# A change to a kernel

A Trainium2 kernel in raw Bass. Each change is traced through the code before it is run; then its result is given, and at the end why.

## The inputs

The reference program's inputs, by name, type and shape:

~~~text
x: float32 [4, 512, 256]
ctx_1024: float32 [4, 512, 256]
itok_BxS2_4_31999: int32 [4, 512]
ctxb_2048x64: float32 [4, 512, 64]
mask_1xS2_bf0: bool [1, 512]
L0_xattn_m_norm_w: float32 [256]
L0_xattn_in_proj_w: float32 [256, 1288]
L0_xattn_conv_w: float32 [768, 4]
L0_xattn_conv_b: float32 [768]
L0_xattn_dt_bias: float32 [8]
L0_xattn_A_log: float32 [8]
L0_xattn_D_skip: float32 [8]
L0_xattn_gnorm_w: float32 [512]
L0_xattn_out_proj_w: float32 [512, 256]
L0_xattn_ca_ln_w: float32 [256]
L0_xattn_ca_ln_b: float32 [256]
L0_xattn_Wq: float32 [256, 256]
L0_xattn_Wk: float32 [256, 256]
L0_xattn_Wv: float32 [256, 256]
L0_xattn_Wo: float32 [256, 256]
L1_xattn_W_q: float32 [256, 128]
L1_xattn_W_k: float32 [256, 128]
L1_xattn_W_v: float32 [256, 128]
L1_xattn_W_o: float32 [128, 256]
L1_xattn_w1: float32 [256, 256]
L1_xattn_b1: float32 [256]
L1_xattn_w2: float32 [256, 256]
L1_xattn_b2: float32 [256]
L2_xattn_q_norm_g: float32 [256]
L2_xattn_q_norm_b: float32 [256]
L2_xattn_kv_norm_g: float32 [256]
L2_xattn_kv_norm_b: float32 [256]
L2_xattn_Wq: float32 [256, 256]
L2_xattn_Wk: float32 [256, 256]
L2_xattn_Wv: float32 [256, 256]
L2_xattn_Wo: float32 [256, 256]
L2_xattn_bo: float32 [256]
L3_xattn_A: float32 [64, 64]
L3_xattn_Bmat: float32 [256, 64]
L3_xattn_Cmat: float32 [64, 256]
L3_xattn_W_in: float32 [256, 256]
L3_xattn_b_in: float32 [256]
L3_xattn_W_qkv: float32 [768, 256]
L3_xattn_b_qkv: float32 [768]
L3_xattn_W_o: float32 [256, 256]
L3_xattn_b_o: float32 [256]
L3_xattn_W_prog: float32 [256, 64]
L3_xattn_b_prog: float32 [256]
L3_xattn_g1: float32 [256]
L3_xattn_beta1: float32 [256]
L3_xattn_g2: float32 [256]
L3_xattn_beta2: float32 [256]
~~~

## The kernel

This version passes the check below. Parts that the changes do not touch are left out, as marked.

~~~python
from contextlib import ExitStack
import numpy as np
import concourse.bass as bass
from concourse import mybir
F32 = mybir.dt.float32
BF16 = mybir.dt.bfloat16
I32 = mybir.dt.int32
ALU = mybir.AluOpType
ACT = mybir.ActivationFunctionType
AX = mybir.AxisListType.X
P = 128
NB = 4
T = 512
D = 256
KD = D // P
NCH = T // P
NT = NB * NCH
# ... lines 18 to 24 left out
HM = 8
HP = DI // HM
XBC = DI + 2 * NST
XG = XBC // P
# ... lines 29 to 54 left out
FIRST_QUAD = [min(i for i, (g, _) in enumerate(QUADS) if g == G) for G in range(NS)]
OCTETS = [(G, w) for G, (c, li, b) in enumerate(STAGES) for w in range(LAYERS[li].quads // 2)]
OCTET_AT = {gw: o for o, gw in enumerate(OCTETS)}
# ... lines 58 to 68 left out
def pack_plan():
    sizes = [
        ("ident", P), ("neghalf", 1), ("inv512", 1),
        ("kvg2", KD), ("kvb2", KD), ("g31", KD), ("b31", KD), ("bk3", KD),
        ("mnorm", KD), ("gnorm", 4), ("convw", XG * CONV), ("convb", XG), ("dtb", HM), ("alog", HM), ("dskip", HM),
# ... lines 74 to 80 stand in the diff
        ("wq3", KD * 256), ("wo3", KD * 256), ("bq3", KD), ("bo3", 256),
        ("win3", KD * 256), ("bin3", KD), ("bmat3", KD * S3), ("g32", KD), ("b32", KD),
        ("at3", S3), ("cmat3", 256),
# ... lines 84 to 91 left out
CUTS = [0] + [PLAN[name][0] for name in ("wk0", "wv0", "inw", "wq0")] + [NPACK]
def after_steps(li):
    step = dict(rd=0, rdT=1, on=2, wo=2, add=3)
# ... lines 95 to 97 left out
    step.update(xT=tp + 1, q=tp + 1, qT=tp + 2, u_hT=tp + 2, u_u=tp + 2, u_out=tp + 3)
# ... lines 99 to 116 left out
def build(nc, x, ctx_in, probs, maskf, pack, kd, vd, out):
    with ExitStack() as stack:
        def sb(name, shape, dt=F32):
            return stack.enter_context(nc.sbuf_tensor(name, shape, dt))
        sems = {}
        def sem(name):
            if name not in sems:
                sems[name] = stack.enter_context(nc.semaphore(name))
            return sems[name]
        W = sb("W", [P, NPACK])
        def w(name, parts=None):
            a, n = PLAN[name]
            v = W[:, a:a + n]
            return v if parts is None else v.rearrange("p (k n) -> p k n", k=parts)
# ... lines 131 to 133 left out
        def wide(ap, n):
            return ap.unsqueeze(2).to_broadcast([P, ap.shape[1], n])
        RES = sb("RES", [P, NT, D])
        res_by_b = RES[:, :, :].rearrange("p (c b) d -> p c b d", b=NB)
        CX = sb("CX", [P, NT, D])
        UTraw = sb("UT", [P, (T + 1) * NB])
# ... lines 140 to 142 left out
        UT = UTraw[0:S3, :].rearrange("p (t b) -> p t b", b=NB)
# ... lines 144 to 149 left out
        negA = sb("negA", [P, HM])
# ... lines 151 to 184 left out
        XT = [(arena[:, 17920:18944] if b == 0 else CX[:, (b - 1) * NCH:b * NCH, :].rearrange("p a d -> p (a d)")
               ).rearrange("p (k t) -> p k t", k=KD) for b in range(NB)]
        dts = UTraw[:, 0:12 * NT * HM].rearrange("p (i a h) -> p i a h", i=12, a=NT)
        Hst = SSraw[:, :].rearrange("p (b n) -> p b n", b=NB)
        a2 = Carve(arena[:, rest:17920])
        class Room:
            def __init__(self, at, seg, i):
                self.y, self.y2, self.xdt, self.zt, self.xr, self.xw, uT = (at.take(DI) for _ in range(7))
                self.uT = uT.rearrange("p (k n) -> p k n", k=4)
                self.seg = seg.rearrange("p (h n) -> p h n", h=HM)
                self.BG = sb(f"BG{i}", [P, 2, P])
                self.st = sb(f"stm{i}", [P, 4])
# ... lines 197 to 203 stand in the diff
        Ks = [kroom.take(KD * T).rearrange("p (g t) -> p g t", g=KD) for _ in range(4)]
        Vs = [a3.take(NCH * D).rearrange("p (k n) -> p k n", k=NCH) for _ in range(4)]
# ... lines 206 to 218 left out
        ps = stack.enter_context(nc.psum_tensor("ps", [P, 8, 512], F32))
        bank = [[ps[:, 4 * s + i, :] for i in range(4)] for s in range(2)]
        psT = ps[:, 4, :]
# ... lines 222 to 227 stand in the diff
            b, at = divmod(k, NCH)
            return None if at == 0 else (b, 2 * (at - 1) + j)
        def number(bg):
            return bg[0] * XG + bg[1]
        def early_out(i):
            at = (ps[:, i // 2, :] if i < 8 else psT if i < 10 else psX[0])
            return at[:, i % 2 * D:i % 2 * D + D]
        warm = sb("warm", [P, 1])
# ... lines 236 to 250 left out
        def _(sp):
# ... lines 252 to 270 left out
            for k in range(NT):
                b, kt = divmod(k, NCH)
                sp.wait_ge(sem("c_dve"), k + 1)
# ... lines 274 to 301 left out
        def _(pool):
# ... lines 303 to 306 left out
            pool.memset(ones_b[:, :], 1.0).then_inc(sem("zeroed"), 1)
            for i in range(NF):
                ins = pool.memset(xpad[i][:, 0:CONV - 1], 0.0)
            ins.then_inc(sem("zeroed"), 1)
# ... lines 311 to 318 left out
            def sum_probs():
                pool.wait_ge(sem("pb_in"), 16)
                nc.gpsimd.tensor_tensor(pbs, pb[:, :, 0, :], pb[:, :, 1, :], ALU.add).then_inc(sem("mod_pb"), 1)
                for i in range(2, NCH):
                    pool.wait_ge(sem("mod_pb"), i - 1)
                    nc.gpsimd.tensor_tensor(pbs, pbs, pb[:, :, i, :], ALU.add).then_inc(sem("mod_pb"), 1)
            def gate_root(k):
# ... lines 326 to 329 left out
                nc.gpsimd.tensor_scalar(t[:, 1:2], t[:, 0:1], 1.0 / DI, 4.0 * EPS, ALU.mult, ALU.add).then_inc(sem("m2_ve"), 1)
# ... lines 331 to 338 left out
            for k in range(NT):
                if k + 2 < NT:
                    c_root(k + 2)
                if k % NCH == NCH - 1 and k + 1 < NT:
# ... lines 343 to 358 stand in the diff
                    norm("pre", 3, 0)
                    norm("pre", 4, 1)
# ... lines 361 to 365 left out
            pool.memset(UT[:, 0, :], 0.0).then_inc(sem("zeroed"), 1)
# ... lines 367 to 382 left out
        def _(act):
            act.wait_ge(sem("par_c"), 16)
            nc.scalar.activation(warm[:, :], col("bk3", 0), ACT.Identity)
            def ctx_ev(k):
                X, s = side[k % 2], k % 2
                act.wait_ge(sem("c_tpn"), k + 1)
# ... lines 389 to 405 left out
            def ctx_values(k):
                act.wait_ge(sem("c_proj"), 4 * k + 3)
                nc.scalar.copy(VS[k % 2][:, 0:384], side[k % 2][0][:, 0:384]).then_inc(sem("c_act"), 1)
            def keep_xT(b):
                act.wait_ge(sem("xt_tp"), 2 * b + 1)
                if b == 0:
                    act.wait_ge(sem("zeroed"), 2)
                nc.scalar.activation(XT[b][:, 0, :], item[0], ACT.Identity, scale=col("mnorm", 0)).then_inc(sem("xt_act"), 1)
            def keep_item(k, j):
# ... lines 415 to 420 left out
                g = f % XG
                nc.scalar.copy(xpad[f % NF][:, CONV - 1:], item[j])
                nc.scalar.activation(acc[f % NF], item[j], ACT.Identity, bias=col("convb", g),
                                     scale=col("convw", g * CONV + CONV - 1)).then_inc(sem("m_fa"), 1)
            def silu(k, j):
# ... lines 426 to 428 left out
                b, g = divmod(f, XG)
                act.wait_ge(sem("m_fc"), (f + 1) * (CONV - 1))
                if f == (NB - 1) * XG:
# ... lines 432 to 434 left out
            for k in range(NT):
# ... lines 436 to 438 left out
                    ctx_ev(k + 1)
                if k == 3:
# ... lines 441 to 449 stand in the diff
                    keep_item(k, 0)
                    keep_item(k, 1)
# ... lines 452 to 454 left out
                if k < NT - 1:
                    keep_item(k, 0)
# ... lines 457 to 464 stand in the diff
                    ins = nc.scalar.activation(first_xT_of[b][:, kk, :], first_bank(b)[:, kk * P:(kk + 1) * P], ACT.Identity,
                                               bias=col("lnb0", kk), scale=col("lng0", kk))
                ins.then_inc(sem("L0_xT"), 1)
            def first_qT(b):
                act.wait_ge(sem("L0_q"), b + 1)
# ... lines 470 to 476 stand in the diff
                r, X = rooms[k % 2], bank[k % 2]
                def intra_weights():
# ... lines 479 to 481 left out
                    for i in range(2):
                        ins = nc.scalar.activation(r.seg[:, 4 * i:4 * i + 4, :].rearrange("p g n -> p (g n)"), X[1 + i], ACT.Exp)
                    ins.then_inc(sem("m_E"), 1)
                if k < NT:
# ... lines 486 to 492 left out
                    nc.scalar.copy(r.BG[:, 0, :], X[0][:, 0:NST])
                    nc.scalar.copy(r.xr, X[3]).then_inc(sem("m_xr"), 1)
                    if k == 0:
                        intra_weights()
                        decays()
                if k:
# ... lines 499 to 501 left out
                    nc.scalar.copy(rooms[(k - 1) % 2].uT.rearrange("p k n -> p (k n)"), bank[(k - 1) % 2][1]).then_inc(sem("m_uT"), 1)
# ... lines 503 to 531 left out
            def keep_last_uT():
                act.wait_ge(sem("m_utp"), NT)
                act.wait_ge(sem("m_out"), NT - 2)
                nc.scalar.copy(rooms[(NT - 1) % 2].uT.rearrange("p k n -> p (k n)"), bank[(NT - 1) % 2][1]).then_inc(sem("m_uT"), 1)
# ... lines 536 to 542 left out
            def evac_xT(name, n, i, g=None, bias=None):
                act.wait_ge(sem(f"{name}_xtp"), n)
                src = psX[i]
                if g is None:
                    nc.scalar.copy(xT[i].rearrange("p k n -> p (k n)"), src[:, 0:D]).then_inc(sem(f"{name}_xT"), 1)
# ... lines 548 to 572 left out
            def chain_of(o, b):
# ... lines 574 to 606 left out
                nc.scalar.copy(UT[:, c * P + 1:(c + 1) * P + 1, b], psX[i][0:S3, 0:P]).then_inc(sem("u_out"), 1)
# ... lines 608 to 629 left out
            def keep_values(Q):
# ... lines 631 to 641 left out
                else:
                    nc.scalar.copy(ov[o % 2][:, q % 2 * P:(q % 2 + 1) * P], psT[:, 0:P]).then_inc(sem("u_cv"), 1)
# ... lines 644 to 678 left out
        def _(dve):
            def mask_parts():
                nc.vector.tensor_scalar(m_tmp[:, 0, :], m_row[:, :].bitcast(I32), -1e9, None, ALU.mult).then_inc(sem("mod_dve"), 1)
# ... lines 682 to 684 left out
                nc.vector.tensor_tensor(m_tmp[:, 1, :], m_tmp[:, 0, :], m_part[:, 0, :], ALU.subtract).then_inc(sem("mod_dve"), 1)
# ... lines 686 to 688 left out
                nc.vector.tensor_tensor(m_tmp[:, 2, :], m_tmp[:, 1, :], m_part[:, 1, :], ALU.subtract).then_inc(sem("mod_dve"), 1)
                dve.wait_ge(sem("mod_dve"), 5)
                nc.vector.tensor_copy(m_part[:, 2, :], m_tmp[:, 2, :]).then_inc(sem("mod_dve"), 1)
            def mod_rows():
                dve.wait_ge(sem("mod_mm"), 2)
                nc.vector.tensor_tensor(cm[S3:, :], item[0][S3:S3 + NB, 0:D], w("bprog3")[S3:S3 + NB, :],
                                        ALU.add).then_inc(sem("mod_dve"), 1)
            own = dict(stats=0, sums=0)
            def norm_stats(kind, n, i, src):
# ... lines 698 to 702 left out
                nc.vector.tensor_scalar(st[i][:, 8:9], st[i][:, 7:8], EPS, None, ALU.add).then_inc(sem(f"{kind}_ve"), 1)
            def norm_rows(kind, n, i, src, dst):
                dve.wait_ge(sem(f"{kind}_rs"), n)
                nc.vector.tensor_scalar(dst, src, st[i][:, 6:7], st[i][:, 9:10], ALU.subtract,
                                        ALU.mult).then_inc(sem(f"{kind}_nrm"), 1)
            def ctx_norm(k):
# ... lines 709 to 711 left out
                if k >= 2:
                    dve.wait_ge(sem("c_tpn"), k - 1)
# ... lines 714 to 722 left out
            def ctx_values(k):
# ... lines 724 to 726 left out
                dve.wait_ge(sem("c_act"), k + 1)
                if k == 0:
                    dve.wait_ge(sem("par_v"), 16)
                nc.vector.tensor_tensor(VS[s][:, 640:896], X[1][:, 256:512], w("bv3"), ALU.add).then_inc(sem("c_dve"), 1)
            def x_square(k):
# ... lines 732 to 739 left out
                if c == NCH - 1:
                    dve.wait_ge(sem("x_ss"), k + 1)
                    nc.vector.tensor_scalar(stx[:, 1, b, :], stx[:, 0, b, :], 1.0 / D, EPS, ALU.mult,
                                            ALU.add).then_inc(sem("x_ve"), 1)
# ... lines 744 to 748 left out
            def keep_xT(b):
                dve.wait_ge(sem("xt_tp"), 2 * b + 2)
                nc.vector.tensor_scalar(XT[b][:, 1, :], item[1], col("mnorm", 1), None, ALU.mult).then_inc(sem("xt_dve"), 1)
            def conv(k, j):
# ... lines 753 to 756 left out
                dve.wait_ge(sem("m_fa"), f + 1)
                for i in range(CONV - 1):
                    if i:
                        dve.wait_ge(sem("m_fc"), f * (CONV - 1) + i)
                    nc.vector.scalar_tensor_tensor(acc[f % NF], xpad[f % NF][:, i:i + T], col("convw", g * CONV + i),
                                                   acc[f % NF], ALU.mult, ALU.add).then_inc(sem("m_fc"), 1)
            def out_weights():
                dve.wait_ge(sem("par1"), 16)
                for k in range(4):
                    ins = nc.vector.tensor_scalar(w("outw", 4)[:, k, :], w("outw", 4)[:, k, :], col("gnorm", k), None, ALU.mult)
                ins.then_inc(sem("weights"), 1)
            def late_weights():
                dve.wait_ge(sem("par_late"), 16)
                nc.vector.tensor_scalar(at2[0:S3, 0:S3], W[0:S3, PLAN["at3"][0]:PLAN["at3"][0] + S3], 0.5, None, ALU.mult)
                nc.vector.tensor_scalar(bq3[:, :], w("bq3"), L3.scale, None, ALU.mult)
                nc.vector.tensor_scalar(half16q[:, :], w("half16"), L1.scale, None, ALU.mult)
                nc.vector.tensor_copy(cm[0:S3, :], W[0:S3, PLAN["cmat3"][0]:PLAN["cmat3"][0] + D]).then_inc(sem("weights"), 1)
            d = lambda k: dts[:, k, :, :]
            def time_steps(b):
                dve.wait_ge(sem("m_dt0"), b + 1)
                ins = nc.vector.tensor_tensor(dts[:, 0, b::NB, :], item[0][:, 0:NCH * HM].rearrange("p (c h) -> p c h", c=NCH),
                                              w("dtb").unsqueeze(1).to_broadcast([P, NCH, HM]), ALU.add)
# ... lines 779 to 815 stand in the diff
            ctx_norm(1)
            dve.wait_ge(sem("early_in"), 32)
            nc.vector.tensor_scalar(keep, keep.bitcast(I32), -1.0, 1.0, ALU.mult, ALU.add)
# ... lines 819 to 821 left out
            dve.wait_ge(sem("zeroed"), 2)
            for k in range(NT):
# ... lines 824 to 840 left out
                if k == NT - 2:
                    softplus_series()
# ... lines 843 to 848 stand in the diff
                if at == NCH - 1 and b + 1 < NB:
                    x_square(NCH * (b + 1) + at)
# ... lines 851 to 857 left out
                    out_weights()
            def first_stats(b):
# ... lines 860 to 865 stand in the diff
                if k == 1:
                    dve.wait_ge(sem("m_silu"), NB * XG)
                if k == NT // 2:
                    late_weights()
                if k == NT - 1:
                    first_rows(0)
                    first_rows(1)
                if k < NT:
                    dve.wait_ge(sem("m_xr"), k + 1)
                    nc.vector.tensor_tensor(r.BG[:, 1, :], X[0][:, P:2 * P], w("tri_le"), ALU.mult).then_inc(sem("m_M"), 1)
# ... lines 876 to 883 stand in the diff
                        dve.wait_ge(sem("m_intra"), k - 1)
                    nc.vector.tensor_tensor(hv(r.xdt), hv(r.xr), wide(dts[:, 10, k, :], HP), ALU.mult).then_inc(sem("m_xdt"), 1)
                    if k >= 2:
                        dve.wait_ge(sem("m_utp"), k - 1)
                    if c:
# ... lines 889 to 891 left out
                        nc.vector.tensor_tensor(hv(r.y), hv(X[1]), wide(dec[:, 0, k, :], HP), ALU.mult).then_inc(sem("m_y"), 1)
                    dve.wait_ge(sem("m_zt"), k + 1)
                    nc.vector.scalar_tensor_tensor(r.zt, r.zt, 1.0, X[3], ALU.add, ALU.mult).then_inc(sem("m_zs"), 1)
                    dve.wait_ge(sem("m_xD"), k + 1)
                    if c:
                        dve.wait_ge(sem("m_y"), Y_AT[k] + 1)
                        nc.vector.tensor_tensor(r.y, r.y, r.y2, ALU.add).then_inc(sem("m_y"), 1)
                if k:
                    dve.wait_ge(sem("m2_rs"), k)
                    dve.wait_ge(sem("m_out"), k)
                    nc.vector.scalar_tensor_tensor(RES[:, k - 1, :], bank[(k - 1) % 2][0][:, 0:D],
                                                   rooms[(k - 1) % 2].st[:, 2:3], RES[:, k - 1, :],
                                                   ALU.mult, ALU.add).then_inc(sem("m_x1"), 1)
# ... lines 905 to 909 left out
                if k < NT:
# ... lines 911 to 913 left out
                    nc.vector.tensor_tensor(r.y, r.y if c else r.y2, X[2], ALU.add).then_inc(sem("m_y"), 1)
                    dve.wait_ge(sem("m_y"), Y_AT[k + 1] - 1)
                    dve.wait_ge(sem("m_zs"), k + 1)
                    nc.vector.tensor_tensor(r.y, r.y, r.zt, ALU.mult).then_inc(sem("m_y"), 1)
                    if 0 < c < NCH - 1:
                        dve.wait_ge(sem("m_xw"), k + 1)
                        nc.vector.tensor_tensor(hv(r.xdt), hv(Hst[:, b, :]), wide(dec[:, 2, k, :], HP), ALU.mult).then_inc(sem("m_Hd"), 1)
# ... lines 921 to 927 left out
                    elif k < FT:
                        dve.wait_ge(sem("m_Hd"), k - NB + 1)
                        dve.wait_ge(sem("m_state"), k + 1)
                        nc.vector.tensor_tensor(Hst[:, b, :], r.xdt, X[3], ALU.add).then_inc(sem("m_H"), 1)
            q, X = rooms[(NT - 1) % 2], bank[(NT - 1) % 2]
            def last_sum():
                dve.wait_ge(sem("m2_rs"), NT)
                dve.wait_ge(sem("m_out"), NT)
                nc.vector.scalar_tensor_tensor(RES[:, NT - 1, :], X[0][:, 0:D], q.st[:, 2:3], RES[:, NT - 1, :],
                                               ALU.mult, ALU.add).then_inc(sem("m_x1"), 1)
# ... lines 938 to 945 left out
            def add(dst, src, other, name, n):
                nc.vector.tensor_tensor(dst, src, other, ALU.add).then_inc(sem(name), 1)
# ... lines 948 to 951 left out
            def chain_of(o, b):
# ... lines 953 to 959 left out
                nc.vector.reciprocal(rden[:, :], den[:, u0 % 32:u0 % 32 + 8]).then_inc(sem("rd"), 1)
# ... lines 961 to 967 left out
                else:
                    nc.vector.tensor_copy(rdw.rearrange("p (h n) -> p h n", h=8), wide(rden[:, :], 32)).then_inc(sem("rdw"), 1)
# ... lines 970 to 972 left out
                if l.dh == 16:
                    nc.vector.tensor_tensor(oT[i][:, wq, :], ov[o % 2][:, 0:P], X[:, D:D + P], ALU.mult).then_inc(sem("on"), 1)
                else:
                    nc.vector.tensor_tensor(oT[i][:, 0:2, :].rearrange("p a n -> p (a n)"), ov[o % 2], X[:, D:],
                                            ALU.mult).then_inc(sem("on"), 1)
# ... lines 978 to 994 left out
                if li == 2:
                    nc.vector.tensor_tensor(orows[i], X[:, D:2 * D], w("bo2"), ALU.add).then_inc(sem("L2_pre"), 1)
# ... lines 997 to 1005 left out
            def silu_step(c, j):
                n = c * P + j
                dve.wait_ge(sem("r_th"), n + 1)
                nc.vector.scalar_tensor_tensor(R2[0:S3, j + 1, :], th3[:, :], 1.0, psR[0:S3, NB * j:NB * (j + 1)],
                                               ALU.add, ALU.mult).then_inc(sem("r_r"), 1)
# ... lines 1011 to 1029 left out
            def keep_odd_values(Q):
# ... lines 1031 to 1036 left out
                nc.vector.scalar_tensor_tensor(ov[o % 2][:, 0:P], psT[:, 0:P], col("half16", 1), ov[o % 2][:, 0:P], ALU.mult,
                                               ALU.add).then_inc(sem("u_cv"), 1)
            def keep_turned(Q, a):
# ... lines 1040 to 1042 left out
                nc.vector.tensor_copy(PT[:, (4 * Q + a) % 8, :, :].rearrange("p k n -> p (k n)"),
                                      ps[:, a, :]).then_inc(sem("u_ev_dve"), 1)
# ... lines 1045 to 1071 left out
            nc.vector.tensor_scalar(R2[0:S3, 0, :], R2[0:S3, 0, :], 0.5, None, ALU.mult).then_inc(sem("e_half"), 1)
            for i in range((NCH - 1) * NB):
                dve.wait_ge(sem("o_mm"), (i | 1) + 1)
                nc.vector.tensor_tensor(RES[:, i, :], RES[:, i, :], early_out(i), ALU.add).then_inc(sem("o_row"), 1)
            dve.wait_ge(sem("e_r"), P)
            nc.vector.tensor_tensor(SS[0:S3, T - P:, :], R2[0:S3, 1:, :], UT[:, T - P + 1:, :], ALU.add).then_inc(sem("e_half"), 1)
            for b in range(NB):
                dve.wait_ge(sem("o_mm"), (NCH - 1) * NB + b + 1)
                row = RES[:, (NCH - 1) * NB + b, :]
                nc.vector.tensor_tensor(row, row, ps[:, b, 0:D], ALU.add).then_inc(sem("o_row"), 1)
        @block.tensor
        def _(pe):
            mm = nc.tensor.matmul
# ... lines 1085 to 1099 left out
            inw = w("inw", KD)
            def ctx_turn(k):
                X = side[k % 2]
                if k >= 2:
                    pe.wait_ge(sem("c_act"), k - 1)
# ... lines 1105 to 1108 left out
                turn(X[0][:, D:2 * D], cn[k % 2], KD).then_inc(sem("c_tpn"), 1)
            def ctx_keys(k):
                X, s = side[k % 2], k % 2
                pe.wait_ge(sem("c_ev"), k + 1)
                if k >= 2:
                    pe.wait_ge(sem("c_dve"), k - 1)
# ... lines 1115 to 1129 left out
            def items(k, j):
                b, at = divmod(k, NCH)
                if at == 0:
                    if k:
                        pe.wait_ge(sem("m_fa"), b * XG + j - 1)
# ... lines 1135 to 1147 left out
                else:
                    pe.wait_ge(sem("m_fa"), f - 1)
# ... lines 1150 to 1153 left out
                g = f % XG
                for kk in range(KD):
                    ins = mm(item[j], inw[:, kk, DI + g * P:DI + (g + 1) * P], XT[b][:, kk, :], start=kk == 0, stop=kk == KD - 1)
                ins.then_inc(sem("m_in"), 1)
            def time_steps(b):
                pe.wait_ge(sem("m_fa"), b * XG + 1)
                for c in range(NCH):
                    for kk in range(KD):
# ... lines 1162 to 1167 stand in the diff
                    ctx_turn(k + 1)
                if k == NT - 1:
# ... lines 1170 to 1175 stand in the diff
                if k < NT - 1:
                    items(k, 1)
                if k % NCH == 1:
                    time_steps(k // NCH)
                if k == 2:
                    pe.wait_ge(sem("m_fa"), 3)
                    pe.wait_ge(sem("mod_pb"), NCH - 1)
                    for b in range(NB):
                        ins = mm(item[0][0:S3, b:b + 1], pbs[:, b, :], w("inv512"), start=True, stop=True)
                    ins.then_inc(sem("mod_mm"), 1)
                if k == 3:
# ... lines 1187 to 1201 stand in the diff
            def first_q(b):
                pe.wait_ge(sem("L0_xT"), b + 1)
                proj_T(first_bank(b)[:, D:], "wq0", first_xT_of[b], L0.groups).then_inc(sem("L0_q"), 1)
            for k in range(NT):
                r, X = rooms[k % 2], bank[k % 2]
                if k == 1:
                    pe.wait_ge(sem("m_dec"), 1)
                    pe.wait_ge(sem("c_dve"), NT)
                    pe.wait_ge(sem("m_fa"), NB * XG)
                c, b = divmod(min(k, NT - 1), NB)
# ... lines 1212 to 1224 stand in the diff
                        pe.wait_ge(sem("m_silu"), XG * (k + 1))
                    for g in range(4):
                        nc.tensor.transpose(X[3][:, g * P:(g + 1) * P], xs[:, g, part], ident)
                    nc.tensor.transpose(X[0][:, 0:P], xs[:, 4, part], ident)
                    mm(X[0][:, P:2 * P], xs[:, 4, part], xs[:, 5, part], start=True, stop=True).then_inc(sem("m_rows"), 1)
# ... lines 1230 to 1234 left out
                if k < NT:
                    pe.wait_ge(sem("m_E"), k + 1)
                    if c:
                        pe.wait_ge(sem("m_H"), k - NB + 1)
                        mm(X[1], xs[:, 5, part], Hst[:, b, :], start=True, stop=True).then_inc(sem("m_z"), 1)
                if k > FT:
                    turn_last_rows()
                if k < NT:
                    pe.wait_ge(sem("m_xr"), k + 1)
                    for kk in range(KD):
                        ins = mm(X[3], XT[b][:, kk, part], inw[:, kk, 0:DI], start=kk == 0, stop=kk == KD - 1)
                    ins.then_inc(sem("m_z"), 1)
                if k:
                    pe.wait_ge(sem("m_uT"), k)
                    proj(bank[(k - 1) % 2][0][:, 0:D], "outw", rooms[(k - 1) % 2].uT, D, 4).then_inc(sem("m_out"), 1)
                if k == NT - 1:
# ... lines 1251 to 1253 left out
                        first_turn(b)
                    for b in FIRST_AT[NT - 2]:
                        first_q(b)
                    pe.wait_ge(sem("m_zs"), NT - 1)
                if k < NT:
                    pe.wait_ge(sem("m_M"), 2 * k + 2)
                    pe.wait_ge(sem("m_xdt"), k + 1)
                    for h in range(HM):
                        ins = mm(X[2][:, h * HP:(h + 1) * HP], r.seg[:, h, :], r.xdt[:, h * HP:(h + 1) * HP], start=True,
                                 stop=True)
                    ins.then_inc(sem("m_intra"), 1)
                    if k < FT:
                        pe.wait_ge(sem("m_xw"), k + 1)
                        pe.wait_ge(sem("m_zs"), k + 1)
                        mm(X[3], r.BG[:, 0, :], r.xw, start=True, stop=True).then_inc(sem("m_state"), 1)
# ... lines 1269 to 1277 left out
            def last_out():
                pe.wait_ge(sem("m_uT"), NT)
                proj(bank[(NT - 1) % 2][0][:, 0:D], "outw", rooms[(NT - 1) % 2].uT, D, 4).then_inc(sem("m_out"), 1)
# ... lines 1281 to 1294 left out
            def chain_of(o, b):
# ... lines 1296 to 1340 left out
                for kk in range(KD):
                    ins = mm(X[0:S3, 0:P], w("bmat3", KD)[:, kk, :], hT[i][:, kk, :], start=kk == 0, stop=kk == KD - 1)
                ins.then_inc(sem("u_u"), 1)
                if c + 1 < NCH:
# ... lines 1345 to 1351 stand in the diff
            def last_preload(part):
                a3 = PLAN["at3"][0]
                weight = W[0:S3, a3:a3 + S3]
                at = (NCH - 1) * P
                if part == 0:
                    pe.wait_ge(sem("r_last"), NCH - 1)
                    pe.wait_ge(sem("u_out"), NB * NCH - 1)
                    mm(psR[0:S3, :], weight, UT[:, at:at + P, :].rearrange("p t b -> p (t b)"),
                       start=True, stop=True, skip_group_check=True).then_inc(sem("e_pre"), 1)
                else:
                    pe.wait_ge(sem("u_out"), NB * NCH)
                    mm(psR[0:S3, NB:].rearrange("p (t b) -> p t b", b=NB)[:, :, NB - 1], weight, UT[:, at + 1:at + P, NB - 1],
                       start=False, stop=True, skip_group_check=True)
            def early_outs(h):
                for i in EARLY_OUT.get(h, ()):
# ... lines 1367 to 1372 left out
                    mm(early_out(i), SS[:, c * P:(c + 1) * P, b], cm[:, :], start=True, stop=True).then_inc(sem("o_mm"), 1)
# ... lines 1374 to 1389 left out
            def scores(Q):
# ... lines 1391 to 1401 left out
                for g in range(4):
                    rows = slice(32 * g, 32 * g + 32)
                    ins = mm(ps[:, g, :], qT[b][rows, q, :], Ks[G % 4][rows, l.key_group(q), :], start=True, stop=l is not L0)
                if l is L0:
                    for g in range(4):
                        rows = slice(32 * g, 32 * g + 3)
                        ins = mm(ps[:, g, :], ones_b[rows, :], m_rows[rows, :], start=False, stop=True)
                ins.then_inc(sem("u_s"), 1)
            def turn_weights(Q, a):
# ... lines 1411 to 1418 left out
                turn((ps[:, 0, :], ps[:, 1, :], psT, psT)[a], Pr[:, a, :], NCH).then_inc(sem("u_tp"), 1)
# ... lines 1420 to 1476 left out
            for b in range(NB):
                mm(ps[:, b, 0:D], SS[:, T - P:, b], cm[:, :], start=True, stop=True).then_inc(sem("o_mm"), 1)
def kernel(**inputs):
# ... lines 1480 to 1488 left out
    def rows(v):
# ... lines 1490 to 1496 left out
    vals = {
# ... lines 1498 to 1504 left out
        "bk3": chan(bqkv[D:2 * D]), "bv3": rows(bqkv[2 * D:]),
        "tri_le": (i[:, None] <= i[None, :]).astype(np.float32),
        "tri_gt": (i[:, None] > i[None, :]).astype(np.float32),
        "ones": np.ones((P, P), np.float32),
        "inw": parts(a("L0_xattn_in_proj_w")), "mnorm": chan(a("L0_xattn_m_norm_w")),
        "gnorm": chan(a("L0_xattn_gnorm_w")),
        "convw": parts(a("L0_xattn_conv_w")), "convb": chan(a("L0_xattn_conv_b")),
        "dtb": rows(a("L0_xattn_dt_bias")), "alog": rows(a("L0_xattn_A_log")), "dskip": rows(a("L0_xattn_D_skip")),
        "outw": parts(a("L0_xattn_out_proj_w")),
# ... lines 1514 to 1517 left out
        "b1": chan(a("L1_xattn_b1")), "b2": rows(a("L1_xattn_b2")),
        "wq2": parts(a("L2_xattn_Wq")), "wo2": parts(a("L2_xattn_Wo")),
        "qg2": chan(a("L2_xattn_q_norm_g")), "qb2": chan(a("L2_xattn_q_norm_b")), "bo2": rows(a("L2_xattn_bo")),
        "wq3": parts(wqkv[:D].T), "wo3": parts(a("L3_xattn_W_o").T), "bq3": chan(bqkv[:D]),
        "bo3": rows(a("L3_xattn_b_o")),
        "win3": parts(a("L3_xattn_W_in").T), "bin3": chan(a("L3_xattn_b_in")), "bmat3": parts(a("L3_xattn_Bmat")),
        "g32": chan(a("L3_xattn_g2")), "b32": chan(a("L3_xattn_beta2")),
# ... lines 1525 to 1530 stand in the diff
    }
    pack = np.zeros((P, NPACK), np.float32)
    for name, (first, n) in PLAN.items():
        pack[:, first:first + n] = vals[name]
    mask = np.zeros((T, 4), np.uint8)
    mask[:, 0] = a("mask_1xS2_bf0").reshape(-1).view(np.uint8)
    nc = bacc.Bacc("TRN2", target_bir_lowering=False, num_devices=1)
    arrays, aps = {}, []
    for name, arr in (("x", a("x")), ("ctx", a("ctx_1024")), ("probs", a("ctxb_2048x64")),
                      ("mask", mask.view(np.int32).reshape(-1)), ("pack", pack)):
        arr = np.ascontiguousarray(arr)
# ... lines 1542 to 1549 left out
~~~

## The check

Each version is built for the chip and then run in the instruction-level simulator with its race detector on. The run must end, and the outputs must be finite and agree with the reference within bounds. A version can fail by a data race, a semaphore race, a deadlock, NaN or inf, wrong values, a read of memory that it has not written, or a refusal by the build. The simulator fills memory that was never written with NaN and refuses most reads of bytes that still belong to an earlier tile. The race detector takes semaphore waits and drains, with what follows from them, as order. Queue order serves between TensorE's matmuls and transposes, except in the row-tile case below; on another engine it does not order a compute instruction's write after an earlier compute instruction's read, whatever the distance. It also counts as data races, when nothing orders them, two engines on one PSUM bank and 32-partition quadrant, reads included; two matmuls from different row tiles of one tiling mode into one bank and quadrant; and two Pool instructions in which different Q7 cores both read or both write the same 16 partitions, the cores being counted from each operand's start partition. A wait on an engine's compute instruction covers its earlier compute instructions. Most reads of SBUF or PSUM bytes last written under another tensor's name are refused, padding included.

## Change 1, to the kernel above

~~~diff
--- before.py
+++ after.py
@@ -74,7 +74,7 @@
         ("wk0", KD * 256), ("wk1", KD * 128), ("wk2", KD * 256), ("wk3", KD * 256),
         ("wv0", KD * 256), ("wv1", KD * 128), ("wv2", KD * 256), ("wv3", KD * 256),
         ("wprog3", 256), ("bprog3", 256), ("bv3", 256),
-        ("inw", KD * 1288), ("tri_le", P), ("tri_gt", P), ("ones", P), ("outw", 4 * 256),
+        ("inw", KD * 1288), ("tri_le", P), ("tri_gt", P), ("ones", P), ("head8", HM), ("outw", 4 * 256),
         ("wq0", KD * 256), ("wo0", KD * 256), ("lng0", KD), ("lnb0", KD),
         ("wq1", KD * 128), ("wo1", 256), ("w1", KD * 256), ("w2", KD * 256), ("b1", KD), ("b2", 256),
         ("wq2", KD * 256), ("wo2", 2 * 256), ("qg2", KD), ("qb2", KD), ("bo2", 256),
@@ -197,7 +197,11 @@
         seg0 = a2.take(HM * P)
         seg1 = a2.take(HM * P)
         rooms = [Room(Carve(W[:, PLAN["wk0"][0]:PLAN["wprog3"][0]]), seg0, 0), Room(a2, seg1, 1)]
-        dAm = sb("dAm", [P, HM, P])
+        dAm = sb("dAm", [P, 2, HM, P], BF16)
+        cs_parts = CX[:, 3 * NCH:, :].rearrange("p a d -> p (a d)").bitcast(BF16).rearrange("p (v k n) -> p v k n", v=2, k=NT)
+        ident_b = UTraw[:, 0:P].bitcast(BF16)[:, 0:P]
+        cs_i = UTraw[:, P:5 * P].bitcast(BF16).rearrange("p (m n) -> p m n", m=NT // 2)
+        cs_j = UTraw[:, 5 * P:9 * P].bitcast(BF16).rearrange("p (m n) -> p m n", m=NT // 2)
         dec = sb("dec", [P, 3, NT, HM])
         a3 = Carve(arena[:, :])
         kroom = Carve(W[:, PLAN["wk0"][0]:PLAN["bv3"][0]])
@@ -222,6 +226,7 @@
         psX = [ps[:, 5, :], ps[:, 6, :]]
         psR = ps[:, 7, :]
         ident = w("ident")
+        cs_T = [ps[:, n, :].bitcast(BF16).rearrange("p (m n) -> p m n", m=NT // 2) for n in (0, 7)]
         side = [[ps[:, 3 * s + i, :] for i in range(3)] for s in range(2)]
         item = [ps[:, 6, :], ps[:, 7, :]]
         def item_of(k, j):
@@ -343,16 +348,24 @@
                     x_root(k // NCH + 1)
                 if k == 0:
                     sum_probs()
-            def masked_dA(k):
-                nc.gpsimd.tensor_tensor(dAm[:, :, :], w("tri_le").unsqueeze(1).to_broadcast([P, HM, P]),
-                                        wide(dts[:, 11, k, :], P), ALU.mult).then_inc(sem("m_dAm"), 1)
-            pool.wait_ge(sem("m_soft"), 19)
+                if k == NT - 3:
+                    pool.wait_ge(sem("c_tpn"), NT)
+                    pool.memset(cs_parts[:, :, :, :], 0.0).then_inc(sem("zeroed"), 1)
+                    pool.wait_ge(sem("zeroed"), 3)
+                    pool.memset(cs_parts[:, 0, :, 32:56], -1.0)
+                    pool.memset(cs_parts[:, 1, :, 0:24], 1.0).then_inc(sem("zeroed"), 1)
+            def head_rows(m):
+                nc.gpsimd.tensor_tensor(dAm[:, m % 2, :, :], cs_j[:, m, :].unsqueeze(1).to_broadcast([P, HM, P]),
+                                        wide(w("head8"), P), ALU.mult).then_inc(sem("m_dAm"), 1)
             pool.wait_ge(sem("par1"), 16)
-            masked_dA(0)
+            pool.wait_ge(sem("m_steps"), 24)
+            head_rows(0)
+            pool.wait_ge(sem("m_steps"), 25)
+            head_rows(1)
             for k in range(NT):
-                if k + 1 < NT:
+                if k % 2 and k + 3 < NT:
                     pool.wait_ge(sem("m_rows"), 2 * k + 1)
-                    masked_dA(k + 1)
+                    head_rows((k + 3) // 2)
                 if k == NT - 2:
                     norm("pre", 1, 0)
                 if k == NT - 1:
@@ -441,9 +454,9 @@
                     act.wait_ge(sem("mod_mm"), 1)
                     nc.scalar.copy(pmT[:, :], item[0][0:S3, 0:NB]).then_inc(sem("mod_pmT"), 1)
                 if k == NT - 2:
-                    act.wait_ge(sem("m_soft"), 3)
-                    nc.scalar.activation(dts[:, 3, :, :], dts[:, 2, :, :], ACT.Exp).then_inc(sem("m_exp"), 1)
-                    nc.scalar.activation(negA[:, :], w("alog"), ACT.Exp).then_inc(sem("m_exp"), 1)
+                    act.wait_ge(sem("m_steps"), 3)
+                    nc.scalar.activation(dts[:, 3, :, :], dts[:, 2, :, :], ACT.Exp).then_inc(sem("m_steps_act"), 1)
+                    nc.scalar.activation(negA[:, :], w("alog"), ACT.Exp).then_inc(sem("m_steps_act"), 1)
                 if k:
                     silu(k - 1, 0)
                 if k == NT - 1:
@@ -457,8 +470,12 @@
                 if k:
                     silu(k - 1, 1)
                 ctx_values(k)
+            act.wait_ge(sem("m_steps"), 23)
+            nc.scalar.copy(cs_parts[:, 1, :, 32:56], cs_parts[:, 0, :, 0:24]).then_inc(sem("m_steps_act"), 1)
             silu(NT - 1, 0)
             silu(NT - 1, 1)
+            act.wait_ge(sem("m_cs"), 4)
+            nc.scalar.copy(cs_i[:, :, :], cs_T[0][:, :, :]).then_inc(sem("m_steps_act"), 1)
             def first_xT(b):
                 act.wait_ge(sem("L0_xtp"), b + 1)
                 for kk in range(KD):
@@ -470,7 +487,7 @@
                 nc.scalar.activation(qT[b][:, 0:L0.quads, :].rearrange("p q n -> p (q n)"), first_bank(b)[:, D:2 * D], ACT.Copy,
                                      scale=L0.scale).then_inc(sem("L0_qT"), 1)
             def decays():
-                act.wait_ge(sem("m_decs"), 1)
+                act.wait_ge(sem("m_cs"), 1)
                 nc.scalar.activation(dec[:, :, :, :].rearrange("p g k n -> p (g k n)"), item[0][:, 0:3 * NT * HM],
                                      ACT.Exp).then_inc(sem("m_dec"), 1)
             for k in range(NT):
@@ -779,37 +796,47 @@
                 ins.then_inc(sem("m_dt"), 1)
             def softplus_front():
                 dve.wait_ge(sem("m_dt"), NB)
-                nc.vector.tensor_scalar(d(1), d(0), 0.0, None, ALU.max).then_inc(sem("m_soft"), 2)
-                dve.wait_ge(sem("m_soft"), 2)
-                nc.vector.scalar_tensor_tensor(d(2), d(1), -2.0, d(0), ALU.mult, ALU.add).then_inc(sem("m_soft"), 1)
+                nc.vector.tensor_scalar(d(1), d(0), 0.0, None, ALU.max).then_inc(sem("m_steps"), 2)
+                dve.wait_ge(sem("m_steps"), 2)
+                nc.vector.scalar_tensor_tensor(d(2), d(1), -2.0, d(0), ALU.mult, ALU.add).then_inc(sem("m_steps"), 1)
             def softplus_series():
-                dve.wait_ge(sem("m_exp"), 1)
-                nc.vector.tensor_scalar(d(4), d(3), 2.0, None, ALU.add).then_inc(sem("m_soft"), 1)
-                dve.wait_ge(sem("m_soft"), 4)
-                nc.vector.reciprocal(d(9), d(4)).then_inc(sem("m_soft"), 1)
-                dve.wait_ge(sem("m_soft"), 5)
-                nc.vector.tensor_tensor(d(5), d(3), d(9), ALU.mult).then_inc(sem("m_soft"), 1)
-                dve.wait_ge(sem("m_soft"), 6)
-                nc.vector.tensor_tensor(d(6), d(5), d(5), ALU.mult).then_inc(sem("m_soft"), 1)
-                dve.wait_ge(sem("m_soft"), 7)
-                nc.vector.tensor_scalar(d(7), d(6), 1.0 / 19, None, ALU.mult).then_inc(sem("m_soft"), 1)
-                series(0, 4)
-            def series(a, b):
-                for n, q in tuple(enumerate((17, 15, 13, 11, 9, 7, 5, 3)))[a:b]:
-                    dve.wait_ge(sem("m_soft"), n + 8)
-                    nc.vector.scalar_tensor_tensor(d(7), d(7), 1.0 / q, d(6), ALU.add, ALU.mult).then_inc(sem("m_soft"), 1)
+                dve.wait_ge(sem("m_steps_act"), 1)
+                nc.vector.tensor_scalar(d(4), d(3), 2.0, None, ALU.add).then_inc(sem("m_steps"), 1)
+                dve.wait_ge(sem("m_steps"), 4)
+                nc.vector.reciprocal(d(9), d(4)).then_inc(sem("m_steps"), 1)
+                dve.wait_ge(sem("m_steps"), 5)
+                nc.vector.tensor_tensor(d(5), d(3), d(9), ALU.mult).then_inc(sem("m_steps"), 1)
+                dve.wait_ge(sem("m_steps"), 6)
+                nc.vector.tensor_tensor(d(6), d(5), d(5), ALU.mult).then_inc(sem("m_steps"), 1)
+                dve.wait_ge(sem("m_steps"), 7)
+                nc.vector.tensor_scalar(d(7), d(6), 1.0 / 19, None, ALU.mult).then_inc(sem("m_steps"), 1)
+                for n, q in enumerate((17, 15, 13, 11, 9, 7, 5, 3)):
+                    dve.wait_ge(sem("m_steps"), n + 8)
+                    nc.vector.scalar_tensor_tensor(d(7), d(7), 1.0 / q, d(6), ALU.add, ALU.mult).then_inc(sem("m_steps"), 1)
             def softplus():
-                series(4, 8)
-                dve.wait_ge(sem("m_soft"), 16)
-                nc.vector.scalar_tensor_tensor(d(8), d(7), 1.0, d(5), ALU.add, ALU.mult).then_inc(sem("m_soft"), 1)
-                dve.wait_ge(sem("m_soft"), 17)
-                nc.vector.scalar_tensor_tensor(d(10), d(8), 2.0, d(1), ALU.mult, ALU.add).then_inc(sem("m_soft"), 1)
-                dve.wait_ge(sem("m_exp"), 2)
-                nc.vector.tensor_scalar(negA[:, :], negA[:, :], -1.0, None, ALU.mult).then_inc(sem("m_exp"), 1)
-                dve.wait_ge(sem("m_exp"), 3)
-                dve.wait_ge(sem("m_soft"), 18)
+                dve.wait_ge(sem("m_steps"), 16)
+                nc.vector.scalar_tensor_tensor(d(8), d(7), 1.0, d(5), ALU.add, ALU.mult).then_inc(sem("m_steps"), 1)
+                dve.wait_ge(sem("m_steps"), 17)
+                nc.vector.scalar_tensor_tensor(d(10), d(8), 2.0, d(1), ALU.mult, ALU.add).then_inc(sem("m_steps"), 1)
+                dve.wait_ge(sem("m_steps_act"), 2)
+                nc.vector.tensor_scalar(negA[:, :], negA[:, :], -1.0, None, ALU.mult).then_inc(sem("m_steps_act"), 1)
+                dve.wait_ge(sem("m_steps_act"), 3)
+                dve.wait_ge(sem("m_steps"), 18)
                 nc.vector.tensor_tensor(d(11), d(10), negA[:, :].unsqueeze(1).to_broadcast([P, NT, HM]),
-                                        ALU.mult).then_inc(sem("m_soft"), 1)
+                                        ALU.mult).then_inc(sem("m_steps"), 1)
+            def decay_parts():
+                cs = item[0][:, 0:NT * HM].rearrange("p (k h) -> p k h", k=NT)
+                part = lambda i: cs_parts[:, 0, :, HM * i:HM * i + HM]
+                nc.vector.tensor_copy(ident_b, ident)
+                dve.wait_ge(sem("m_cs"), 1)
+                dve.wait_ge(sem("zeroed"), 4)
+                nc.vector.tensor_copy(part(0), cs).then_inc(sem("m_steps"), 1)
+                dve.wait_ge(sem("m_steps"), 20)
+                nc.vector.tensor_tensor(d(9), cs, part(0), ALU.subtract).then_inc(sem("m_steps"), 1)
+                dve.wait_ge(sem("m_steps"), 21)
+                nc.vector.tensor_copy(part(1), d(9)).then_inc(sem("m_steps"), 1)
+                dve.wait_ge(sem("m_steps"), 22)
+                nc.vector.tensor_tensor(part(2), d(9), part(1), ALU.subtract).then_inc(sem("m_steps"), 1)
             dve.wait_ge(sem("cin0"), 16)
             dve.wait_ge(sem("par_c"), 16)
             ctx_norm(0)
@@ -843,6 +870,7 @@
                 if k == NT - 1:
                     softplus()
                     ctx_keys(k)
+                    decay_parts()
                 conv(k, 0)
                 if k == NT - 1:
                     conv(k, 1)
@@ -860,6 +888,10 @@
                 norm_stats("pre", b + 1, b % 2, RES[:, b, :])
             def first_rows(b):
                 norm_rows("pre", b + 1, b % 2, RES[:, b, :], first_nrm[b])
+            dve.wait_ge(sem("m_cs"), 2)
+            nc.vector.tensor_copy(cs_j[:, 0, :], cs_T[1][:, 0, :]).then_inc(sem("m_steps"), 1)
+            dve.wait_ge(sem("m_cs"), 3)
+            nc.vector.tensor_copy(cs_j[:, 1:, :], cs_T[1][:, 1:, :]).then_inc(sem("m_steps"), 1)
             hv = lambda a: a.rearrange("p (h n) -> p h n", h=HM)
             for k in range(NT):
                 r, X, (c, b) = rooms[k % 2], bank[k % 2], divmod(k, NB)
@@ -876,8 +908,8 @@
                     dve.wait_ge(sem("m_M"), 2 * k + 1)
                     if k == 0:
                         dve.wait_ge(sem("m_E"), 1)
-                    nc.vector.tensor_tensor(r.seg, r.seg, r.BG[:, 1, :].unsqueeze(1).to_broadcast([P, HM, P]),
-                                            ALU.mult).then_inc(sem("m_M"), 1)
+                    nc.vector.scalar_tensor_tensor(r.seg, r.seg, 1.0, r.BG[:, 1, :].unsqueeze(1).to_broadcast([P, HM, P]),
+                                                   ALU.min, ALU.mult).then_inc(sem("m_M"), 1)
                     if 2 <= k < FT + 2:
                         dve.wait_ge(sem("m_H"), k - 1)
                     elif k >= 2:
@@ -1162,6 +1194,13 @@
                         ins = mm(item[0][:, c * HM:(c + 1) * HM], XT[b][:, kk, c * P:(c + 1) * P], inw[:, kk, DI + XBC:],
                                  start=kk == 0, stop=kk == KD - 1)
                 ins.then_inc(sem("m_dt0"), 1)
+            def decays():
+                pe.wait_ge(sem("m_fa"), NB * XG - 1)
+                pe.wait_ge(sem("m_steps"), 19)
+                for q, name in enumerate(("tri_le", "tri_gt", "ones")):
+                    ins = mm(item[0][:, q * NT * HM:(q + 1) * NT * HM], w(name), dts[:, 11, :, :].rearrange("p a h -> p (a h)"),
+                             start=True, stop=True)
+                ins.then_inc(sem("m_cs"), 1)
             ctx_turn(0)
             for k in range(NT):
                 if k + 1 < NT:
@@ -1170,6 +1209,8 @@
                     items(k, 0)
                     items(k, 1)
                 ctx_keys(k)
+                if k == NT - 1:
+                    decays()
                 if k < NT - 1:
                     items(k, 0)
                 ctx_values(k)
@@ -1187,15 +1228,20 @@
                     pe.wait_ge(sem("m_fa"), 5)
                     a = PLAN["wprog3"][0]
                     mm(item[0][S3:S3 + NB, 0:D], pmT[:, :], W[0:S3, a:a + D], start=True, stop=True).then_inc(sem("mod_mm"), 1)
+            pe.wait_ge(sem("m_steps_act"), 4)
+            pe.wait_ge(sem("m_fa"), NB * XG)
+            for m in range(NT // 2):
+                ins = nc.tensor.transpose(cs_T[1][:, m, :], cs_parts[:, 1, 2 * m:2 * m + 2, :].rearrange("p k n -> p (k n)"), ident_b)
+                if m == 0:
+                    ins.then_inc(sem("m_cs"), 1)
+            ins.then_inc(sem("m_cs"), 1)
+            pe.wait_ge(sem("c_act"), NT - 1)
+            pe.wait_ge(sem("c_dve"), NT - 1)
+            for m in range(NT // 2):
+                ins = nc.tensor.transpose(cs_T[0][:, m, :], cs_parts[:, 0, 2 * m:2 * m + 2, :].rearrange("p k n -> p (k n)"), ident_b)
+            ins.then_inc(sem("m_cs"), 1)
             pe.wait_ge(sem("c_act"), NT)
-            pe.wait_ge(sem("c_dve"), NT - 1)
-            pe.wait_ge(sem("m_fa"), NB * XG - 1)
             pe.wait_ge(sem("weights"), 1)
-            pe.wait_ge(sem("m_soft"), 19)
-            for q, name in enumerate(("tri_le", "tri_gt", "ones")):
-                ins = mm(item[0][:, q * NT * HM:(q + 1) * NT * HM], w(name), dts[:, 11, :, :].rearrange("p a h -> p (a h)"),
-                         start=True, stop=True)
-            ins.then_inc(sem("m_decs"), 1)
             def first_turn(b):
                 pe.wait_ge(sem("pre_nrm"), b + 1)
                 turn(first_bank(b)[:, 0:D], first_nrm[b], KD).then_inc(sem("L0_xtp"), 1)
@@ -1212,13 +1258,16 @@
                 part = slice(c * P, (c + 1) * P)
                 xs = xc[b]
                 if k < NT:
-                    pe.wait_ge(sem("m_dAm"), k + 1)
+                    pe.wait_ge(sem("m_dAm"), k // 2 + 1)
+                    if k == 0:
+                        pe.wait_ge(sem("m_steps_act"), 5)
                     if k >= 2:
                         pe.wait_ge(sem("m_uT"), k - 1)
                         pe.wait_ge(sem("m_x1"), k - 1)
                         pe.wait_ge(sem("m_H" if k < FT + 2 else "m_zs"), k - 1)
+                    m, rows = k // 2, slice(k % 2 * 64, k % 2 * 64 + 64)
                     for i in range(2):
-                        ins = mm(X[1 + i], w("tri_gt"), dAm[:, 4 * i:4 * i + 4, :].rearrange("p h n -> p (h n)"),
+                        ins = mm(X[1 + i], cs_i[rows, m, :], dAm[rows, m % 2, 4 * i:4 * i + 4, :].rearrange("p h n -> p (h n)"),
                                  start=True, stop=True)
                     ins.then_inc(sem("m_rows"), 1)
                     if k < NB:
@@ -1345,7 +1394,7 @@
                     yield from queries("pre", L0, n + NB, b, next_steps(NEXT, 7), ("u_out", n))
             def preload(c):
                 a3 = PLAN["at3"][0]
-                pe.wait_ge(sem("zeroed"), 3)
+                pe.wait_ge(sem("zeroed"), 5)
                 pe.wait_ge(sem("u_out"), NB * (c + 1))
                 mm(psR, W[0:S3, a3:a3 + P], UT[:, c * P:(c + 1) * P, :].rearrange("p t b -> p (t b)"),
                    start=True, stop=True, skip_group_check=True)
@@ -1525,6 +1574,7 @@
         "at3": half(a("L3_xattn_A").T), "cmat3": half(a("L3_xattn_Cmat")), "wprog3": half(a("L3_xattn_W_prog").T),
         "bprog3": rows(a("L3_xattn_b_prog")),
         "half16": np.stack([i // 16 % 2 == 0, i // 16 % 2 == 1], 1).astype(np.float32),
+        "head8": ((i[:, None] % 8 == np.arange(8)) & (i[:, None] % 32 < 24)).astype(np.float32),
         "neghalf": np.full((P, 1), -0.5, np.float32),
         "inv512": np.full((P, 1), 1.0 / T, np.float32),
         "eyeb": (i[:, None] == S3 + np.arange(NB)[None, :]).astype(np.float32),
~~~

### Trace

1. The hunks in order.
- Pack plan: `("head8", HM)` is inserted between `ones` and `outw`.
- SBUF views: `dAm` becomes bf16 [P,2,8,128]. `cs_parts` lies over CX rows 12..15. `ident_b`, `cs_i` and `cs_j` lie over UTraw.
- PSUM views: `cs_T` is bf16 over banks 0 and 7.
- Pool: memsets of `cs_parts` with two more `zeroed` counts, and `head_rows(m)` for a pair of steps.
- ACT: `m_steps`/`m_steps_act` renames, a copy into `cs_parts[:, 1, :, 32:56]`, a copy into `cs_i`, and `decays` on `m_cs`.
- DVE: the series is merged, `decay_parts` and two `cs_j` copies are added, and the seg multiply gains `ALU.min`.
- PE: `decays()` moves into the k=15 trip, 8+8 transposes are added, and seg matmuls contract 64 rows.
- `preload` waits `zeroed` 5; `head8` values are added.

2. Sizes. `dAm` was 8*128*4 = 4096 bytes and is 2*8*128*2 = 4096. CX rows 12..15 hold 1024 fp32 = 2048 bf16 = 2*16*64. `cs_i` and `cs_j` are each 512 fp32 = 1024 bf16 = 8*128. The pack grows by 32 bytes per partition. `head8` sits between the cuts `inw` and `wq0`, and Pool waits `par1` before reading it. The slices that end at `wprog3` and `bv3` lie before the insertion. These close.

3. Does the memset hit live CX? XT[3] is CX 8..11, so rows 12..15 hold context only. Pool at k=13 has already issued `c_root(15)` and waits `c_tpn` 16. That transpose reads `cn`, which the norm made from CX row 15. The read of CX is therefore over, and the wait depends on no later Pool work. `zeroed` runs 1, 2, 3, 4, then 5 for the UT memset, and `preload` asks for 5. The second memset group waits 3. This closes.

4. UTraw overlaps. dts slot i occupies columns 128i..128i+127. `ident_b` covers part of slot 0, `cs_i` slots 1..4, `cs_j` slots 5..8. `decay_parts` reuses slot 9. Slots 10 and 11 stay intact. DVE's own waits up to `m_steps` 18 cover the readers of 0..9, and ACT writes `cs_i` after waiting `m_steps` 23. The name is UTraw throughout. The UT memset at columns 0..3 comes after Pool waited `m_rows`, whose PE instructions follow the transposes that read `ident_b`.

5. Counts of `m_steps`: 2, 3, 4, 5, 6, 7, 8, eight series steps to 16, then 17, 18, 19, then 20..23 in `decay_parts`, then 24 and 25. `m_steps_act` is ACT 1, 2, DVE 3, ACT 4, ACT 5. ACT's fourth waits `m_steps` 23, which follows DVE's third, so no other increment can meet the wait for 3. `m_cs` is 1 (`decays`), 2 (transpose m=0), 3 (transpose m=7), 4 (bank 0).

6. Is there a cycle at k=15? PE `decays()` waits `m_fa` 23 and `m_steps` 19. DVE runs `softplus()` before its own `ctx_keys(15)`. PE then issues `ctx_values`. ACT finishes its loop and waits `m_steps` 23, which needs `m_cs` 1 and `zeroed` 4. PE then waits `m_steps_act` 4. No printed wait points backward.

7. Bank 6: `m_fa` 23 means item f=22 in `item[0]` is out, so `decays()` may write. DVE reads bank 6 in `decay_parts`. ACT's `decays` reads it later, after its wait for `m_steps` 23, so the two readers are ordered. Bank 0: `c_act` and `c_dve` at NT-1 release `side[0]`, and ACT reads it after `m_cs` 4. PE step k=0 waits `m_steps_act` 5 before reusing that bank.

8. Bank 7. PE waits `m_steps_act` 4 and `m_fa` 24, so the last reader of `item[1]` is done. Then
`for m in range(NT // 2): ins = nc.tensor.transpose(cs_T[1][:, m, :], ...)` with `if m == 0: ins.then_inc(sem("m_cs"), 1)`.
`cs_T[1]` is `ps[:, 7, :]` as bf16 [8,128]: 2048 bytes, one bank. Transpose m=0 writes bytes 0..255 and raises `m_cs` to 2. Transposes m=1..7 write bytes 256..2047 of the same bank on all four quadrants, and PE waits for nothing between them.
DVE does `dve.wait_ge(sem("m_cs"), 2)` and then `nc.vector.tensor_copy(cs_j[:, 0, :], cs_T[1][:, 0, :])`, a read of bank 7 on all 128 partitions.

9. Does anything order that read against transposes 1..7? They are issued after the increment to 2, so the wait for 2 does not cover them. The wait for `m_cs` 3 comes only after the copy is issued. PE does not wait for `m_steps` 24 before m=1. Of the printed DVE waits ahead of it, those for `m_fa`, `c_act`, `zeroed` 4 and `m_cs` 1 come from work before these transposes, and those for `m_fc` and `m_steps` from DVE's own work. The bytes are disjoint, but the Trainium skill's PSUM page says a TensorE write and a VectorE read of one bank and quadrant collide even at disjoint columns. The check counts that as a data race. This one stays open.

10. `dAm` slots. `head_rows(2)` at k=1 waits `m_rows` 3, so steps 0 and 1 have read slot 0. `head_rows(3)` at k=3 waits 7, for slot 1. `head_rows(7)` at k=11 is the last. PE waits `m_dAm` k//2+1. Rows 0:64 go with even k into banks 1 and 2, rows 64:128 with odd k into banks 5 and 6. Different row tiles thus never share a bank. Both matmul operands are bf16 and start on the same partition.

11. The arithmetic. Before, the product over `tri_gt` and `tri_le*dA` gave, at partition j and column i, the sum of dA over j<p<=i, that is cs[i]-cs[j] for i>=j. This is negative, as `negA` is. Now lhsT rows 0..23 hold the parts of cs[j] and rhs holds 1; rows 32..55 hold -1 against the parts of cs[i]. The result is cs[j]-cs[i].

12. Is the sign undone later? ACT's Exp on `X[1 + i]` has no scale. For i>j the exponent is positive, exp exceeds 1, and `ALU.min` with 1.0 turns the decay into 1. The mask `tri_le` keeps exactly those entries. The decay inside a chunk is lost: finite but wrong. Even if exp overflows for i>j, the min bounds it. For i<j it is small and masked.

13. Weighing. Two faults stand. The unordered bank 7 accesses of step 9 exist on every schedule as far as semaphores order them, and the detector would meet them during the run. The reversed exponent of step 12 would show only when the outputs are compared. The forecast is a data race on PSUM bank 7, with wrong values as the second candidate.

Verdict before the run: it fails with a data race (chance of passing: 3 in 100).

### Result

The version failed with a data race.

~~~text
PsumBankConflict: PSUM bank conflict (core 0): DVE READ(ps) and the earlier PE WRITE(ps) both use PSUM bank 7, partitions 0-31, and nothing orders them: the earlier instruction is PE instruction #544 and engine DVE is only synchronized with PE instructions through #537.
Prior Instruction I-12541 :  PE Matmult out=[dt.bfloat16@ps_set+8064:[[8192, 128], [1, 128]]] in=[dt.bfloat16@UT_set:[[4104, 128], [1, 128]], dt.bfloat16@CX_set+8064:[[8192, 128], [1, 128]]] start_tensor_calc=True stop_tensor_calc=True is_transpose=True tile_size=(128, 128) tile_position=(0, 0)  update:S[m_cs]++1
Current Instruction I-7265 : DVE TensorCopy wait:S[m_cs]>=2 out=[dt.bfloat16@UT_set+1280:[[4104, 128], [1, 128]]] in=[dt.bfloat16@ps_set+7168:[[8192, 128], [1, 128]]]  update:S[m_steps]++1
~~~

## Trying a fix

Step 9 found this: PE #537 is the m=0 transpose, #544 the m=7 one, writing `ps` offset 8064 while DVE, released by `m_cs` 2, reads 7168. The wait must cover #544, so 3. Step 12's reversed exponent is mended too, by exchanging the constants.

~~~diff
--- before.py
+++ after.py
@@ -353,6 +353,6 @@
                     pool.memset(cs_parts[:, :, :, :], 0.0).then_inc(sem("zeroed"), 1)
                     pool.wait_ge(sem("zeroed"), 3)
-                    pool.memset(cs_parts[:, 0, :, 32:56], -1.0)
-                    pool.memset(cs_parts[:, 1, :, 0:24], 1.0).then_inc(sem("zeroed"), 1)
+                    pool.memset(cs_parts[:, 0, :, 32:56], 1.0)
+                    pool.memset(cs_parts[:, 1, :, 0:24], -1.0).then_inc(sem("zeroed"), 1)
             def head_rows(m):
                 nc.gpsimd.tensor_tensor(dAm[:, m % 2, :, :], cs_j[:, m, :].unsqueeze(1).to_broadcast([P, HM, P]),
@@ -889,5 +889,5 @@
             def first_rows(b):
                 norm_rows("pre", b + 1, b % 2, RES[:, b, :], first_nrm[b])
-            dve.wait_ge(sem("m_cs"), 2)
+            dve.wait_ge(sem("m_cs"), 3)
             nc.vector.tensor_copy(cs_j[:, 0, :], cs_T[1][:, 0, :]).then_inc(sem("m_steps"), 1)
             dve.wait_ge(sem("m_cs"), 3)
~~~

`m_cs` reaches 3 at the last bank 7 transpose, which needs nothing from the waiting DVE copy, so no cycle arises; the next write there, at k=1, follows DVE's k=0 work through `m_M`. Exchanged constants give -cs[j]+cs[i], and `ALU.min` bounds only masked entries. All semaphore counts and space totals stay. The remaining risk is a later fault in left-out code, such as a lost ordering from the thinned `m_rows` waits. Chance of passing: 77 in 100.

The patched version produced NaN or inf.

~~~text
NonfiniteError: dt.float32@ps_set+512:[[4096, 128], [1, 512]]_acted has 24377 nonfinite elements, 37.19635009765625%
~~~

### A second try, on top of the first

The bank 7 race is gone and a fault it hid now shows. `ps` offset 512 is bank 1, `X[1]` of an even step, heads 0 to 3; 24377 of 128*512 = 65536 elements, 37.2%, are nonfinite after ACT's Exp. The masked triangle is 4*8128 = 32512. Before the change `tri_gt` against `tri_le*dA` left masked exponents at 0; the 64-row seg matmuls give cs[i]-cs[j] everywhere, positive for i<j, and it likely passes fp32's exp range of about 88. The first try's sign is needed: the old one overflows the kept triangle alike. `ALU.min` acts only after Exp, too late. The repair must bound the exponent before Exp: DVE takes min with 0 in `X[1]` and `X[2]` after `m_rows` 2k+1, and ACT waits for `m_steps` 26+k. Kept exponents are never positive, so stay unchanged.

~~~diff
--- before.py
+++ after.py
@@ -497,4 +497,5 @@
                     if k >= 2:
                         act.wait_ge(sem("m_intra"), k - 1)
+                    act.wait_ge(sem("m_steps"), 26 + k)
                     for i in range(2):
                         ins = nc.scalar.activation(r.seg[:, 4 * i:4 * i + 4, :].rearrange("p g n -> p (g n)"), X[1 + i], ACT.Exp)
@@ -896,4 +897,8 @@
             for k in range(NT):
                 r, X, (c, b) = rooms[k % 2], bank[k % 2], divmod(k, NB)
+                dve.wait_ge(sem("m_rows"), 2 * k + 1)
+                for i in range(2):
+                    ins = nc.vector.tensor_scalar(X[1 + i], X[1 + i], 0.0, None, ALU.min)
+                ins.then_inc(sem("m_steps"), 1)
                 if k == 1:
                     dve.wait_ge(sem("m_silu"), NB * XG)
~~~

Every exponent becomes at most 0, so Exp stays finite. `m_steps` stood at 25 before the loop, so step k raises it to 26+k. PE reuses bank 1 only after `m_E` and bank 2 after `m_M`. The risks are left-out code: if the DVE loop runs past NT-1 the new wait deadlocks, and if `intra_weights` is called for another step than its trip's k, the count is off. A DVE wait ahead of the clamp could also close a cycle. Chance of passing: 60 in 100.

The patched version passed the check.

The run confirms the four hunks of the two tries together, not each alone; the only run with the old signs stopped at the race, and nothing was run on a chip. They cure the faults. The early `cs_j[:, 0, :]` copy is given up: it now follows all eight transposes, so the m=0 increment releases no copy by itself. DVE's clamp now stands between the seg matmuls and Exp. The place of the later `intra_weights` calls was guessed at; the later `ALU.min` could be dropped. The second try names a DVE loop past NT-1 as a risk in left-out code, but its bound is printed: `for k in range(NT)`. In the masked half the clamp mainly serves the check: by the kernel's arithmetic the min with 1.0 turns an infinity into 1 and the mask then makes it 0.

## Why change 1 failed

The check, and the skill's PSUM page, go by bank and 32-partition quadrant, so disjoint bytes do not help, and a wait on one transpose says nothing of those issued after it. Before the change the one increment, `m_decs`, came on the last of three matmuls into bank 6.

A second fault lay behind it: the check refuses a nonfinite activation result, even one that a later min and mask would remove. Before, `tri_gt` against `tri_le*dA` gave 0 at masked places. A difference of two running sums of negative terms is positive on one side of the diagonal, whichever sign it has. Here it can pass the range of exp, so for this check it must be bounded before Exp.

A chip would be harmed whenever the two accesses of bank 7 overlap: the PSUM page measures a TensorE write against a VectorE read, even at disjoint columns, as `PSUM_COLLISION` with mostly wrong data read. Not run there.

The trace in hindsight. The forecast was right. Steps 8 and 9 decided it. Step 9 rested partly on DVE lines left out; the message's "only synchronized with PE instructions through #537" settles that.

One detail of step 12 is false and one falls short. "The mask `tri_le` keeps exactly those entries" (i>j): the mask is `i[:, None] <= i[None, :]`, so the diagonal is kept too; there the exponent is 0 and the factor 1. "Even if exp overflows for i>j, the min bounds it" holds for the value after the min, but not for the check, which stopped the first try's run at the nonfinite result of Exp itself.

Step 13 is false where it says that the reversed exponent "would show only when the outputs are compared". With the old signs the exponents for i>j have the same sizes as those that overflowed for i<j in the first try, so the check would refuse the result of Exp first.

The reversed exponent of steps 11 and 12 was reached by no run. Its arithmetic recounts as cs[j]-cs[i]. The patched version has the memset values 1.0 and -1.0, giving cs[i]-cs[j], and clamps that at 0 before Exp. The trace did not foresee that overflow as a failure.

To carry over. When an early semaphore increment releases a VectorE or ScalarE access to part of a PSUM bank, check whether TensorE instructions issued after it still write that bank and quadrant with nothing that orders them against the access. Disjoint columns do not help, and a wait on the first transpose does not cover the later ones. When an exponent becomes a difference of running sums, check its masked half too: if Exp can overflow there, a min or mask after it comes too late for a check that refuses a nonfinite activation result.
